# A change to a kernel

A Trainium2 kernel in Tile. Each change is traced through the code before it is run; then its result is given, and at the end why.

## The inputs

The reference program's inputs, by name, type and shape:

~~~text
L0_attn_inputs: float32 [8, 1024, 128]
L0_attn_ln_gamma: float32 [128]
L0_attn_ln_beta: float32 [128]
L0_attn_Wq: float32 [16, 16]
L0_attn_bq: float32 [16]
L0_attn_Wk: float32 [16, 16]
L0_attn_bk: float32 [16]
L0_attn_Wv: float32 [16, 16]
L0_attn_bv: float32 [16]
L0_attn_Wp: float32 [16, 16]
L0_attn_u_bias: float32 [8, 16]
L0_attn_v_bias: float32 [8, 16]
L0_attn_Wo: float32 [128, 128]
L0_attn_bo: float32 [128]
L0_ffn_Wr1: float32 [128, 64]
L0_ffn_br1: float32 [64]
L0_ffn_ln_scale: float32 [64]
L0_ffn_ln_bias: float32 [64]
L0_ffn_Wr2: float32 [64, 8]
L0_ffn_br2: float32 [8]
L0_ffn_W1: float32 [8, 128, 1024]
L0_ffn_b1: float32 [8, 1024]
L0_ffn_W2: float32 [8, 512, 128]
L0_ffn_b2: float32 [8, 128]
~~~

## The kernel

This version passes the check below. Parts that the changes do not touch are left out, as marked.

~~~python
import math
from contextlib import ExitStack
import numpy as np
import concourse.bass as bass
import concourse.bass_types as bass_types
import concourse.tile as tile
from concourse import mybir
from concourse.masks import make_identity
from concourse._compat import with_exitstack
F32 = mybir.dt.float32
BF16 = mybir.dt.bfloat16
I32 = mybir.dt.int32
AF = mybir.ActivationFunctionType
ALU = mybir.AluOpType
AX = mybir.AxisListType
PSUM = bass.MemoryType.PSUM
P = 128
NB, S, D = 8, 1024, 128
H, DH = 8, 16
HG = 4
NG = H // HG
NT = S // P
NTT = NB * NT
QB = 512
NQ = S // QB
TQ = QB // P
NE, FF = 8, 512
NFC = FF // P
DR = 64
BT = 256
HB = BT // P
WBUFS, XBUFS = 4, 7
NPAIR = 2 * NB * S
NBLK = NPAIR // BT + NE - 1
NB_A = NB - 2
# ... lines 36 to 38 left out
REG = NB * S + BT
KB = NB * S // BT
XW = D + 2
WW = 2 * FF + NFC * D + 2 * NFC + 1
SCALE = 1.0 / math.sqrt(D)
BIG = -1.0e30
PBUFS = 3
NRT = 2 * NT
ROUTES = {1: 0, 3: NRT, 5: 2 * NRT, 7: 3 * NRT}
C_PPAD, C_RPAD = 0, 256
C_BM, C_ONE, C_BLK = 768, 776, 777
C_END = 905
def _constants():
# ... lines 52 to 88 left out
    rev = np.tile(NE - np.arange(NE), (P, 1))
# ... lines 90 to 111 left out
def kernel_body(ctx: ExitStack, tc: tile.TileContext, a: dict, out: bass.AP):
# ... lines 113 to 115 left out
    keep = ctx.enter_context(tc.tile_pool(name="keep", bufs=1))
    dram = ctx.enter_context(tc.tile_pool(name="dram", bufs=1, space=bass.MemoryType.DRAM))
    xs = dram.tile([NE * REG + BT, XW], F32, name="xs")
    ys = dram.tile([NPAIR + NB2 * BT, D], F32, name="ys")
    xall = keep.tile([P, NTT, D], F32, name="xall")
    nc.sync.dma_start(xall[:, 0:NT, :], x_v[:, 0:NT, :])
    ident = keep.tile([P, P], F32, name="ident")
    make_identity(nc, ident)
    ones = keep.tile([P, P], F32, name="ones")
    nc.gpsimd.memset(ones, 1.0)
    wr1_sb = keep.tile([P, DR], F32, name="wr1_sb")
    wr2_sb = keep.tile([DR, NE], F32, name="wr2_sb")
    wr2h = keep.tile([DR, NE], F32, name="wr2h")
    lns = keep.tile([DR, 2], F32, name="lns")
    lt = keep.tile([P, P], F32, name="lt")
    rev = keep.tile([P, NE], F32, name="rev")
    rows_bc = keep.tile([P, DR + NE + D], F32, name="rows_bc")
    mv1 = keep.tile([P, NTT, 2], F32, name="mv1")
    mv2 = keep.tile([P, NTT, 2], F32, name="mv2")
    r1 = keep.tile([P, NTT], F32, name="r1")
    offs = keep.tile([P, NE], F32, name="offs")
    dsts = keep.tile([P, NTT, 2], I32, name="dsts")
    zero = keep.tile([P, HB * XW], F32, name="zero")
    onesb = keep.tile([P, P], BF16, name="onesb")
    nc.vector.memset(onesb, 1.0)
    ltb = keep.tile([P, P], BF16, name="ltb")
    wo_p = keep.tile([P, D], F32, name="wo_p")
    rxs = [keep.tile([P, QB], F32, name=f"rx{g}") for g in range(NG)]
    brow = keep.tile([P, 2, NBLK], I32, name="brow")
    yoff = keep.tile([P, NB2, HB], I32, name="yoff")
    base = keep.tile([P, 2, NE], F32, name="base")
    rem_a = keep.tile([P, NE], F32, name="rem_a")
    rk = ctx.enter_context(tc.tile_pool(name="rk", bufs=1))
    rk3 = ctx.enter_context(tc.tile_pool(name="rk3", bufs=3))
    inv = dram.tile([2, P, TQ * HG], F32, name="inv")
    rk2 = ctx.enter_context(tc.tile_pool(name="rk2", bufs=2))
    ps_ms = ctx.enter_context(tc.tile_pool(name="ps_ms", bufs=1, space=PSUM))
    def bank(name):
        return ps_ms.tile([P, QB], F32, name=name, tag="ms")
    outbox, sent, fetched, tails = [], [], [], []
    def apart(these, earlier):
        for i in these:
            for j in earlier:
                tc.declare_no_dep(i, j, reason="other rows")
    def late_scatter(scatter, k, n):
        ins = scatter(k, n).ins
        apart([ins], fetched + tails)
        sent.append(ins)
    def rsqrt(pool, r, var, eps, use=""):
        n = var.shape[1]
        v = pool.tile([P, NRT], F32, name="rs_v", tag=f"rs_v{use}")[:, 0:n]
        s = pool.tile([P, NRT], F32, name="rs_s", tag=f"rs_s{use}")[:, 0:n]
        nc.vector.tensor_scalar(v, var, float(eps), None, ALU.add)
        nc.vector.tensor_scalar(s.bitcast(I32), v.bitcast(I32), 1, None, ALU.logical_shift_right)
        yield -1
        nc.vector.tensor_scalar(r.bitcast(I32), s.bitcast(I32), -1.0, 1597463007.0, ALU.mult, ALU.add)
        yield -1
        for _ in range(3):
            nc.vector.tensor_tensor(s, r, r, ALU.mult)
            nc.vector.scalar_tensor_tensor(s, s, -0.5, v, ALU.mult, ALU.mult)
            yield -1
            nc.vector.scalar_tensor_tensor(r, s, 1.5, r, ALU.add, ALU.mult)
            yield -1
    def moments(pool, mv, src, n):
        st = pool.tile([P, 6], F32, name=f"st_{n}", tag="bnst")
        nc.vector.bn_stats(st, src)
        nc.vector.bn_aggr(mv[:, n, :], st)
    def col(mv, k):
        return mv[:, :, k:k + 1].rearrange("p n o -> p (n o)")
    xs_v = bass_types.dram_disjoint_views(xs, 2 * NTT)
# ... lines 186 to 188 left out
    with ExitStack() as at:
        apk = at.enter_context(tc.tile_pool(name="apk", bufs=2))
        acst = at.enter_context(tc.tile_pool(name="acst", bufs=1))
        sct = [at.enter_context(tc.tile_pool(name=f"ps_s{k}", bufs=1, space=PSUM)) for k in range(6)]
        ps_av = at.enter_context(tc.tile_pool(name="ps_av", bufs=1, space=PSUM))
        gb = acst.tile([P, 2], F32, name="gb")
        blk = acst.tile([P, P], F32, name="blk")
        nc.scalar.dma_start(blk, a["cst"][:, C_BLK:C_BLK + P])
        kus = [acst.tile([P, S], F32, name=f"ku{g}") for g in range(NG)]
        kls = [acst.tile([P, S + 1], F32, name=f"kl{g}") for g in range(NG)]
        for t in kls:
            nc.vector.memset(t[:, S:S + 1], 0.0)
        identb = acst.tile([P, P], BF16, name="identb")
        make_identity(nc, identb)
        mu = acst.tile([P, P + 1], BF16, name="mu")
# ... lines 204 to 206 left out
        wide = acst.tile([P, (2 * TQ - 1) * P], F32, name="wide")
# ... lines 208 to 212 left out
        blkb = acst.tile([P, P], BF16, name="blkb")
# ... lines 214 to 216 left out
        spl = [acst.tile([P, TQ, P], BF16, name=f"spl{k}") for k in range(2)]
        for t in spl:
            nc.vector.memset(t, 0.0)
        wv_p = acst.tile([P, HG, NG, DH], F32, name="wv_p")
        bv = acst.tile([P, 1], F32, name="bv")
        halfs = acst.tile([P, NG], F32, name="halfs")
        vas = [acst.tile([P, NT, HG, 3, DH], F32, name=f"va{k}") for k in range(2)]
# ... lines 224 to 227 left out
        wc = [acst.tile([P, 2, P], F32, name=f"wc{g}") for g in range(NG)]
        bias = [acst.tile([P, 2], F32, name=f"bias{g}") for g in range(NG)]
        with tc.tile_pool(name="setup", bufs=1) as sp:
            cst = sp.tile([P, C_BLK], F32, name="cst")
            nc.scalar.dma_start(cst, a["cst"][:, 0:C_BLK])
            small = sp.tile([DH, 4, DH], F32, name="small")
            for i, n in enumerate(("Wq", "Wk", "Wv", "Wp")):
                nc.scalar.dma_start(small[:, i, :], a[n])
            sb = sp.tile([DH, 3], F32, name="sb")
            for i, n in enumerate(("bq", "bk", "bv")):
                nc.scalar.dma_start(sb[:, i:i + 1], a[n].rearrange("(p o) -> p o", o=1))
            rep = sp.tile([DH, P], F32, name="rep")
            nc.scalar.dma_start(rep, a["rep"])
            uv = sp.tile([P, 2], F32, name="uv")
# ... lines 242 to 245 left out
            row = sp.tile([1, DR + NE + D], F32, name="row")
# ... lines 247 to 271 left out
            rp = sp.tile([P, 67], F32, name="rp")
# ... lines 273 to 279 left out
            def blocks(dst, i, h0, n):
                nc.vector.tensor_tensor(
                    dst,
                    rp[:, DH * i:DH * i + DH].unsqueeze(1).to_broadcast([P, n, DH]),
                    cst[:, C_BM + h0:C_BM + h0 + n].unsqueeze(2).to_broadcast([P, n, DH]),
                    ALU.mult,
                )
            wq_p = [sp.tile([P, HG, 32], F32, name=f"wq_p{g}") for g in range(NG)]
            wk_p = [sp.tile([P, HG, 32], F32, name=f"wk_p{g}") for g in range(NG)]
# ... lines 289 to 293 left out
            wq_b = sp.tile([P, H, DH], F32, name="wq_b")
            blocks(wq_b, 0, 0, H)
            wp_b = sp.tile([P, H, DH], F32, name="wp_b")
# ... lines 297 to 299 left out
            wqT = sp.tile([P, P], F32, name="wqT")
            nc.vector.tensor_copy(wqT, pt[:, 0:P])
            bcol = sp.tile([P, 2], F32, name="bcol")
            nc.vector.tensor_tensor(bcol, uv, rp[:, 64:65].to_broadcast([P, 2]), ALU.add)
            for g in range(NG):
# ... lines 305 to 308 left out
                gm = sp.tile([P, 2, P], F32, name=f"gm{g}")
# ... lines 310 to 320 left out
        ap1 = at.enter_context(tc.tile_pool(name="ap1", bufs=1))
        ap2 = at.enter_context(tc.tile_pool(name="ap2", bufs=2))
        app = at.enter_context(tc.tile_pool(name="app", bufs=PBUFS))
        blocks_ = [(b, g, qc) for b in range(NB) for g in range(NG) for qc in range(NQ)]
        units = [_units(qc) for qc in range(NQ)]
        NU = len(units[0])
        a_units = [("own", TQ - 1)] + [("oth", t) for t in range(TQ)] + [("dia", 0)] + [("own", t) for t in range(TQ - 1)]
        def flat(t):
            return t.rearrange("p j c -> p (j c)")
        def prepare(b):
            sl = slice(b * NT, (b + 1) * NT)
            for n in range(b * NT, (b + 1) * NT):
                moments(rk, mv1, xall[:, n, :], n)
                if n % 2:
                    yield
            var, var2 = col(mv1, 1)[:, sl], rk.tile([P, NT], F32, name=f"var2{b}", tag="var2")
            rb = rk.tile([P, NT], F32, name=f"rb{b}", tag="rb")
            yield from rsqrt(rk, r1[:, sl], var, 1e-5, "p")
            nc.vector.tensor_tensor(var2, r1[:, sl], r1[:, sl], ALU.mult)
            nc.vector.tensor_tensor(var2, var2, var, ALU.mult)
            yield
            yield from rsqrt(rk, rb, var2, 1e-5, "p")
            nc.vector.tensor_tensor(r1[:, sl], r1[:, sl], rb, ALU.mult)
            xn = ap1.tile([P, NT, D], F32, name=f"xn{b}", tag="xn")
            nc.gpsimd.tensor_tensor(xn, xall[:, sl, :], col(mv1, 0)[:, sl].unsqueeze(2).to_broadcast([P, NT, D]), ALU.subtract)
            nc.gpsimd.tensor_tensor(xn, xn, r1[:, sl].unsqueeze(2).to_broadcast([P, NT, D]), ALU.mult)
            yield
            nc.gpsimd.tensor_tensor(xall[:, sl, :], xall[:, sl, :], rows_bc[:, DR + NE:].unsqueeze(1).to_broadcast([P, NT, D]), ALU.add)
            xts[b] = xt = ap1.tile([P, S], F32, name=f"xT{b}", tag="xT")
# ... lines 350 to 356 left out
        def spare(name):
            return ap2.tile([P, 2, TQ, P], F32, name=name, tag="up")[:, 0].rearrange("p t c -> p (t c)")
        def keys(b, g, s):
            u, xt, kl, ku, bs = f"{b}_{g}", xts[b], kls[g], kus[g], bias[g]
            tbs = []
            for hf in range(NQ):
                tb = apk.tile([P, 2, QB], F32, name=f"tb{u}_{hf}", tag="tb")
                nc.sync.dma_start(tb, a["tab"][g][:, :, hf * QB:hf * QB + QB])
                tbs.append(tb)
            yield 8
            z = apk.tile([P, S + 1], F32, name=f"z{u}", tag="z")
            zu = apk.tile([P, S], F32, name=f"zu{u}", tag="zu")
            kt = ap1.tile([P, S], F32, name=f"kt{u}", tag="kt")
            s.update(zs=(z, zu), ks=(kl, ku))
            nc.vector.memset(z[:, S:S + 1], 0.0)
            yield
            for hf in range(NQ):
                c, tb = slice(hf * QB, hf * QB + QB), tbs[hf]
                for k, t in enumerate((z, kt)):
                    yield 0
                    pq = bank(f"pq{u}_{hf}_{k}")
                    nc.tensor.matmul(pq, lhsT=wc[g][:, k, :], rhs=xt[:, c], start=True, stop=True)
                    nc.vector.scalar_tensor_tensor(t[:, c], pq, bs[:, k:k + 1], tb[:, k, :], ALU.add, ALU.mult)
                    yield
                zs = spare(f"zs{u}_{hf}")
                nc.gpsimd.tensor_scalar(zs, kt[:, c], halfs[:, 1:2], None, ALU.mult)
                nc.gpsimd.tensor_tensor(z[:, c], z[:, c], zs, ALU.add)
            for j in range(HG):
                r, e = 32 * j, 32 * j + DH
                nc.sync.dma_start(kl[r:e, 0:S], kt[r:e, :])
                nc.sync.dma_start(ku[r:e, :], kt[r:e, :])
                nc.sync.dma_start(zu[r:e, :], z[r:e, 0:S])
                nc.sync.dma_start(zu[e:r + 32, :], z[e:r + 32, 1:S + 1])
            yield
        def values(b):
            xt, va = xts[b], vas[b % 2]
            vt = ap2.tile([P, S + 1], F32, name=f"vt{b}", tag="vt")
            for g in range(NG):
                state[b, g].update(vt=vt, va=va[:, :, :, g:g + 2, :])
            nc.vector.memset(vt[:, S:S + 1], 0.0)
            for hf in range(NQ):
                c = slice(hf * QB, hf * QB + QB)
                yield 0
                pv = bank(f"pv{b}_{hf}")
                nc.tensor.matmul(pv, lhsT=wv_p.rearrange("p j g d -> p (j g d)"), rhs=xt[:, c], start=True, stop=True)
                nc.scalar.activation(vt[:, c], pv, AF.Identity, bias=bv)
                yield
            for hf in range(NQ):
                yield 0
                pt = bank(f"vt{b}_{hf}")
                for n in range(TQ):
                    k = hf * QB + n * P
                    nc.tensor.transpose(pt[:, n * P:(n + 1) * P], vt[:, k:k + P], ident)
                to = va[:, hf * TQ:(hf + 1) * TQ].rearrange("p n j o d -> p (n j) o d")
                pt_ = pt.rearrange("p (m g d) -> p m g d", g=NG, d=DH)
                for g in range(NG):
                    nc.scalar.copy(to[:, :, 2 * g, :], pt_[:, :, g, :])
                yield
        def band(n):
            b, g, qc = blocks_[n]
            s, q0 = state[b, g], qc * QB
            pd = ap1.tile([P, QB], F32, name=f"pd{n}", tag="pd")
# ... lines 419 to 425 left out
            bs = ap3.tile([P, QB], F32, name=f"bs{n}", tag="bs")
# ... lines 427 to 435 left out
        def scores(k):
            return sct[k].tile([P, QB], F32, name=f"sc{k}", tag=f"sc{k}")
        def pieces_a(n, k):
            qc = blocks_[n][2]
            q0, o0 = qc * QB, (1 - qc) * QB
            kind, t = a_units[k]
            if kind == "dia":
                return [(1, q0 + t * P, q0 + t * P, P, t * P) for t in range(TQ)]
            if kind == "oth":
                return [(1 - qc, q0 + t * P, o0, QB, 0)]
            w = (t + 1) * P
            return [(0, q0 + t * P, q0, w, 0)] + ([(1, q0 + t * P, q0 + w, QB - w, w)] if t < TQ - 1 else [])
        def pieces_b(n, k):
            qc = blocks_[n][2]
            return [(up, kt * P, qc * QB + c0, c1 - c0, c0) for up, kt, c0, c1 in units[qc][k][0]]
# ... lines 451 to 466 left out
        def open_a(n, k):
            kind, t = a_units[k]
            return (kind, blocks_[n][2], t) == ("oth", 0, TQ - 1)
        def greatest(n, k, js, ps):
# ... lines 471 to 475 left out
            for j, p in zip(js, ps):
                if kind == "oth":
                    nc.vector.tensor_reduce(oth[:, t, j:j + 1], p, AX.X, ALU.max)
                else:
                    m0 = (TQ - 1 - t) * P
                    jk = ap1.tile([P, QB], F32, name=f"jk{n}_{k}_{j}", tag="jk")
                    nc.vector.tensor_tensor_reduce(jk, p, wide[:, m0:m0 + QB], 1.0, 3.0 * BIG,
                                                   ALU.add, ALU.max, own[:, t, j:j + 1])
        def copy_up(n, js, i, p, up):
            nc.scalar.copy(up[:, i].rearrange("p t c -> p (t c)"), p)
        def diagonal(n, js, up):
            nc.gpsimd.affine_select(out=up, in_=up, compare_op=ALU.is_ge, fill=BIG, base=-2,
                                    pattern=[[0, len(js)], [0, TQ], [1, P]], channel_multiplier=-1)
            yield
            nc.vector.tensor_reduce(mx[n][:, 3].rearrange("p t j -> p j t")[:, js[0]:js[0] + len(js), :], up, AX.X, ALU.max)
            yield
        def lower(n, j, p, first):
            r = slice(32 * j, 32 * j + 32)
            nc.tensor.matmul(p, lhsT=onesb[r, :], rhs=mts[n][r, :], start=first, stop=not first)
        def power(n, k, js, ps, between):
            if (n, k) not in pxs:
                pxs[n, k] = app.tile([P, HG, QB], F32, name=f"px{n}_{k}", tag="px")
            for j, p in zip(js, ps):
                nc.scalar.activation(pxs[n, k][:, j, :], p, AF.Exp)
                if between:
                    between.pop(0)()
        def cut(n, k):
            px = pxs[n, k]
            for up, c, lo, hi in units[blocks_[n][2]][k][1]:
                w = px[:, :, lo:hi]
                if up == 2:
                    nc.gpsimd.memset(px[0:1, :, lo:hi], 0.0)
                elif up:
                    nc.gpsimd.affine_select(out=w, in_=w, compare_op=ALU.is_ge, fill=0.0, base=c - P - 2 - lo,
                                            pattern=[[0, HG], [-1, hi - lo]], channel_multiplier=1)
                else:
                    nc.gpsimd.affine_select(out=w, in_=w, compare_op=ALU.is_ge, fill=0.0, base=0,
                                            pattern=[[0, HG], [1, hi - lo]], channel_multiplier=-1)
        def shifts(n):
            sp_ = spl[n % 2].rearrange("p t (j x) -> p t j x", x=32)
            most = ap2.tile([P, TQ, HG], F32, name=f"most{n}", tag="most")
# ... lines 517 to 525 left out
            pt = ps_ms.tile([P, QB], BF16, name=f"mt{n}", tag="ms")
            for t in range(TQ):
                nc.tensor.transpose(pt[:, t * P:(t + 1) * P], spl[n % 2][:, t, :], identb)
            mts[n] = ap3.tile([P, QB], BF16, name=f"mT{n}", tag="mT")
            nc.scalar.copy(mts[n], pt)
            yield
        def weigh(n, k, split):
            b, g, qc = blocks_[n]
            va, px = state[b, g]["va"], pxs.pop((n, k))
            if k == 0:
                avs[n] = ps_av.tile([P, QB], F32, name=f"av{n}", tag="av")
# ... lines 537 to 545 left out
        def beside(n):
# ... lines 547 to 551 left out
            eb = ap1.tile([P, QB], F32, name=f"eb{n}", tag="eb")
# ... lines 553 to 559 left out
        def close(n):
            b, g, qc = blocks_[n]
            cx = rk3.tile([P, QB], F32, name=f"cx{n}", tag="cx")
            nc.vector.tensor_tensor(cx, avs.pop(n), ebs.pop(n), ALU.add)
            sm = rk2.tile([P, TQ * HG], F32, name=f"sm{n}", tag="sm")
# ... lines 565 to 568 left out
            rd = rk2.tile([P, TQ * HG], F32, name=f"rd{n}", tag="rd")
# ... lines 570 to 598 left out
        def small(name, shape, u, dt=F32):
            return rk.tile([P] + shape, dt, name=f"{name}{u}", tag=name)
        def route(t0, late):
            u, sl, nt = f"{t0}", slice(t0, t0 + NRT), NRT
            quads = [range(k, k + TQ) for k in range(0, nt, TQ)]
            n_q = len(quads)
            w = [P, TQ, D]
            wh = [P, TQ, DR]
            rw = small("rw", [nt, XW], u)
            r2 = small("r2", [nt], u)
            yield from rsqrt(rk, r2, col(mv2, 1)[:, sl], 1e-5)
            def rows(q):
                qs = slice(t0 + q[0], t0 + q[-1] + 1)
                xn = rw[:, q[0]:q[-1] + 1, 0:D]
                nc.gpsimd.tensor_tensor(xn, xall[:, qs, :], col(mv2, 0)[:, qs].unsqueeze(2).to_broadcast(w), ALU.subtract)
                nc.gpsimd.tensor_tensor(xn, xn, r2[:, q[0]:q[-1] + 1].unsqueeze(2).to_broadcast(w), ALU.mult)
            hs = small("hs", [nt, DR], u)
            mvh = small("mvh", [nt, 2], u)
            xlTs, hTs, ths = {}, {}, {}
            def turned(q):
                pt = bank(f"yt{u}_{q[0]}")
                for i, n in enumerate(q):
                    nc.tensor.transpose(pt[:, i * P:(i + 1) * P], rw[:, n, 0:D], ident)
                xlTs[q] = rk2.tile([P, QB], F32, name=f"xlT{u}_{q[0]}", tag="xlT")
                nc.scalar.copy(xlTs[q], pt)
            def narrowed(q):
                ph = bank(f"ph{u}_{q[0]}")[:, 0:TQ * DR].rearrange("p (n k) -> p n k", k=DR)
                xlT = xlTs.pop(q)
                for i in range(TQ):
                    nc.tensor.matmul(ph[:, i, :], lhsT=xlT[:, i * P:(i + 1) * P], rhs=wr1_sb, start=True, stop=True)
                nc.vector.tensor_tensor(hs[:, q[0]:q[-1] + 1, :], ph, rows_bc[:, 0:DR].unsqueeze(1).to_broadcast(wh), ALU.add)
            rows(quads[0])
            yield
            rows(quads[1])
            yield
            for i in range(n_q + 2):
                if i < n_q:
                    yield 0
                    turned(quads[i])
                    if i + 2 < n_q:
                        rows(quads[i + 2])
                if i >= 2:
                    for n in quads[i - 2][0:2]:
                        moments(rk2, mvh, hs[:, n, :], n)
                yield
                if 1 <= i <= n_q:
                    yield 0
                    narrowed(quads[i - 1])
                if i >= 2:
                    for n in quads[i - 2][2:4]:
                        moments(rk2, mvh, hs[:, n, :], n)
                yield
            rh = small("rh", [nt], u)
            yield from rsqrt(rk, rh, col(mvh, 1), 1e-6)
            lg = small("lg", [nt, NE], u)
            def scaled(q):
                hq = hs[:, q[0]:q[-1] + 1, :]
                nc.gpsimd.tensor_tensor(hq, hq, col(mvh, 0)[:, q[0]:q[-1] + 1].unsqueeze(2).to_broadcast(wh), ALU.subtract)
                nc.gpsimd.tensor_tensor(hq, hq, rh[:, q[0]:q[-1] + 1].unsqueeze(2).to_broadcast(wh), ALU.mult)
            def turned2(q):
                pt = bank(f"ht{u}_{q[0]}")[0:DR, :]
                for i, n in enumerate(q):
                    nc.tensor.transpose(pt[:, i * P:(i + 1) * P], hs[:, n, :], ident)
                hTs[q] = hT = rk2.tile([DR, QB], F32, name=f"hT{u}_{q[0]}", tag="hT")
                if late:
                    nc.scalar.activation(hT, pt, AF.Gelu_apprx_tanh, bias=lns[:, 1:2], scale=lns[:, 0:1])
                    return
                nc.scalar.activation(hT, pt, AF.Identity, bias=lns[:, 1:2], scale=lns[:, 0:1])
                ths[q] = th = rk.tile([DR, QB], F32, name=f"th{u}_{q[0]}", tag="th")
                nc.gpsimd.tensor_tensor(th, hT, hT, ALU.mult)
                nc.gpsimd.tensor_scalar(th, th, 0.044715, 1.0, ALU.mult, ALU.add)
                nc.gpsimd.tensor_tensor(th, th, hT, ALU.mult)
            def logits(q):
                pl = bank(f"pl{u}_{q[0]}")[:, 0:TQ * NE].rearrange("p (n k) -> p n k", k=NE)
                hT = hTs.pop(q)
                for i in range(TQ):
                    nc.tensor.matmul(pl[:, i, :], lhsT=hT[:, i * P:(i + 1) * P], rhs=wr2_sb if late else wr2h, start=True, stop=True)
                nc.vector.tensor_tensor(lg[:, q[0]:q[-1] + 1, :], pl, rows_bc[:, DR:DR + NE].unsqueeze(1).to_broadcast([P, TQ, NE]), ALU.add)
            scaled(quads[0])
            yield
            for i in range(n_q + 2 - late):
                if i < n_q:
                    yield 0
                    turned2(quads[i])
                    if i + 1 < n_q:
                        scaled(quads[i + 1])
                if not late and 1 <= i <= n_q:
                    q = quads[i - 1]
                    nc.vector.scalar_tensor_tensor(hTs[q], ths.pop(q), 1.0, hTs[q], ALU.add, ALU.mult)
                yield
                k = i - 1
                if 0 <= k < n_q:
                    yield 0
                    logits(quads[k])
                if not late and i < n_q:
                    q = quads[i]
                    nc.scalar.activation(ths[q], ths[q], AF.Tanh, scale=0.7978845608028654)
                yield
            def over(t):
                return t.unsqueeze(2).to_broadcast([P, nt, NE])
            ex, tt = small("ex", [nt, NE], u), small("tt", [nt, NE], u)
            ss = [small(f"s{k}", [nt, NE], u) for k in range(2)]
# ... lines 701 to 707 left out
            def first(sel, src, m):
                nc.vector.tensor_reduce(m, src, AX.X, ALU.max)
                nc.vector.tensor_tensor(tt, src, over(m), ALU.is_equal)
                yield
                nc.vector.tensor_tensor(tt, tt, rev.unsqueeze(1).to_broadcast([P, nt, NE]), ALU.mult)
                nc.vector.tensor_reduce(top, tt, AX.X, ALU.max)
                yield
                nc.vector.tensor_tensor(sel, tt, over(top), ALU.is_equal)
                yield
# ... lines 717 to 741 left out
            for k in range(2):
# ... lines 743 to 746 left out
                nc.vector.tensor_copy(slot[:, :, k], top)
            def labels(k):
                nc.gpsimd.tensor_copy(rw[:, :, D:D + 1], ms[k].unsqueeze(2))
                nc.gpsimd.tensor_copy(rw[:, :, D + 1:XW].bitcast(I32), dsts[:, sl, k:k + 1])
            def scatter(k, n):
                return nc.gpsimd.indirect_dma_start(
                    xs_v[2 * (t0 + n) + k], bass.IndirectOffsetOnAxis(ap=slot[:, n, k:k + 1], axis=0), rw[:, n, :], None)
            if late:
                for k in range(2):
                    outbox.append(lambda k=k: labels(k))
                    outbox.extend(lambda k=k, n=n: late_scatter(scatter, k, n) for n in range(nt))
                return
            for k in range(2):
                labels(k)
                yield
                for n in range(nt):
                    scatter(k, n)
                    if n % 2:
                        yield
                if k == 0:
                    for _ in range(3):
                        yield
        def flat_of(tag, name, nb, m):
            t = rk2.tile([P, QB], F32, name=f"{tag}{name}", tag="xlT")
            return t[:, 0:nb * m].rearrange("p (i e) -> p i e", e=m)
        def blocks_of(nb, n, name):
# ... lines 773 to 776 left out
            yield
            nc.vector.tensor_scalar(tri, tri, 0.0, None, ALU.is_ge)
            nc.vector.tensor_tensor(tri, tri, n.unsqueeze(1).to_broadcast([P, m, m]), ALU.mult)
            yield
            ends = small(f"ends{name}", [m], "")
# ... lines 782 to 796 left out
        def tab(name, pattern, base=0, chan=0):
            t = rk.tile([P] + [c for _, c in pattern], F32, name=name, tag=name)
            nc.gpsimd.iota(t, pattern=pattern, base=base, channel_multiplier=chan, allow_small_or_imprecise_dtypes=True)
            return t
        def count(n, c, op, first):
            m = c.shape[1]
            st = rk2.tile([P, QB], F32, name=f"st{first}", tag="xlT")[:, 0:m * KB].rearrange("p (e k) -> p e k", k=KB)
            nc.gpsimd.iota(st, pattern=[[0, m], [BT, KB]], base=first * BT, channel_multiplier=0, allow_small_or_imprecise_dtypes=True)
            yield
            nc.vector.tensor_tensor(st, c.unsqueeze(2).to_broadcast([P, m, KB]), st, op)
            yield
            nc.vector.tensor_reduce(n, st, AX.X, ALU.add)
            yield
# ... lines 810 to 888 left out
        cxs, xts, state, bands, mx, mts, pxs, avs, ebs = {}, {}, {}, {}, {}, {}, {}, {}, {}
        groups = [(b, g) for b in range(NB) for g in range(NG)]
        ap3 = at.enter_context(tc.tile_pool(name="ap3", bufs=2))
        LAG_B, LAG_W = NU + 2, NU + 4
        total = len(blocks_) * NU
        last = total + LAG_W
        never = 2 * last
        side = []
        def add(slot, due, gap, make, *args):
            side.append((2 * slot, due, gap, make, args))
        for m, (b, g) in enumerate(groups):
            state[b, g] = {}
            t0 = 2 * NU * m
            if m > 0:
                if g == 0:
                    add(t0 - 3 * NU - 3, t0 - 9, 1, prepare, b)
                add(t0 - NU - 1, t0 - 2, 1, keys, b, g, state[b, g])
                if g == 0:
                    add(t0 - NU + 7, t0 + 6, 1, values, b)
        for n in range(len(blocks_)):
            t0 = NU * n
            add(t0 + 2, t0 + 6, 3, band, n)
            add(t0 + LAG_B + 2, t0 + LAG_B + 8, 1, beside, n)
        def run(gen):
            for _ in gen:
                pass
        with tc.manual_schedule():
            run(prepare(0))
            run(keys(0, 0, state[0, 0]))
            run(values(0))
            side.sort(key=lambda e: e[0])
            live, routes = [], []
            def aside(h, sparing):
                if routes and not any(e["due"] == never for e in live):
                    live.append(dict(due=never, next=h + 1, gap=1, gate=False, steps=routes.pop(0)))
                while side and side[0][0] <= h:
                    _, due, gap, make, args = side.pop(0)
                    live.append(dict(due=due, next=h, gap=gap, gate=False, steps=make(*args)))
                used = False
                more = 0 if h < 2 * (NU * 4 * NB_A) else 1 if h < 2 * total and not sparing else 3 if h >= 2 * total else 0
                waiting = sum(e["gate"] and e["next"] <= h for e in live)
                for e in sorted(live, key=lambda e: e["due"]):
                    while e["next"] <= h:
                        if e["gate"]:
                            if used or (sparing and waiting < 2 and h // 2 < e["due"] < never):
                                break
                            used, e["gate"] = True, False
                        did = next(e["steps"], "end")
                        if did is None and e["due"] == never and more > 0:
                            more -= 1
                            continue
                        if did == "end":
                            live.remove(e)
                            break
                        if did == 0:
                            e["gate"] = True
                        else:
                            e["next"] = h + (abs(did) if isinstance(did, int) else e["gap"])
            def now(t, lag):
                return divmod(t - lag, NU) if lag <= t < total + lag else None
            free, soon = [0, 1], [2, 3, 4, 5]
            begun = {}
            for t in range(last):
                ua, ub = now(t, 0), now(t, LAG_B)
                if ua and ua[1] == 0:
                    mx[ua[0]] = ap2.tile([P, 4, TQ, HG], F32, name=f"mx{ua[0]}", tag="mx")
                for half in range(2):
# ... lines 956 to 977 left out
                    if ua and a_units[ua[1]][0] == "dia":
                        up = ap2.tile([P, 2, TQ, P], F32, name=f"up{ua[0]}_{half}", tag="up")
# ... lines 980 to 995 left out
                    elif w:
                        run(av)
                        if w[1] == NU - 1:
                            cl = close(w[0])
                            next(cl)
                            live.append(dict(due=t + 8, next=2 * t + 3, gap=2 if t < last - NU else 1, gate=False, steps=cl))
                    if half == 1 and ua and ua[1] == NU - 1:
                        sh = shifts(ua[0])
                        next(sh)
                        live.append(dict(due=0, next=2 * t + 4, gap=1, gate=False, steps=sh))
                    aside(2 * t + half, half == 0)
            late = [e["steps"] for e in sorted(live, key=lambda e: e["due"])]
            assert not side and all(e["due"] < never for e in live)
    ys_v = bass_types.dram_disjoint_views(ys, NBLK * HB)
    wp = ctx.enter_context(tc.tile_pool(name="wp", bufs=WBUFS))
    xp = ctx.enter_context(tc.tile_pool(name="xp", bufs=XBUFS))
    f2 = ctx.enter_context(tc.tile_pool(name="f2", bufs=2))
    f3 = ctx.enter_context(tc.tile_pool(name="f3", bufs=3))
    f5 = ctx.enter_context(tc.tile_pool(name="f5", bufs=5))
    ps_h = ctx.enter_context(tc.tile_pool(name="ps_h", bufs=4, space=PSUM))
    ps_x = ctx.enter_context(tc.tile_pool(name="ps_x", bufs=1, space=PSUM))
    ps_y = ctx.enter_context(tc.tile_pool(name="ps_y", bufs=1, space=PSUM))
    ps_t = ctx.enter_context(tc.tile_pool(name="ps_t", bufs=1, space=PSUM))
    def fetch(to, src, k, i, most, n):
        row = nc.sync.value_load(brow[0:1, k, i:i + 1], min_val=0, max_val=most)
        rows = src[bass.ds(row, n), :]
        if n > P:
            rows = rows.rearrange("(p r) x -> p (r x)", p=P)
        return nc.sync.dma_start(to, rows).ins
    def fetch_rows(i):
        xb = xp.tile([P, HB, XW], F32, name=f"xb{i}", tag="xb")
        ins = fetch(xb.rearrange("p r x -> p (r x)"), xs, 1, i, NE * REG, BT)
        if i < NB1:
            apart([ins], sent + tails)
            fetched.append(ins)
        return xb
    def fetch_weights(i):
        wb = wp.tile([P, WW], F32, name=f"wb{i}", tag="wb")
        fetch(wb, a["wx"], 0, i, (NE - 1) * P, P)
        return wb
    def turn_in(i, xb):
        pt = ps_x.tile([P, BT], F32, name=f"xp{i}", tag="x")
        for k in range(HB):
            nc.tensor.transpose(pt[:, k * P:(k + 1) * P], xb[:, k, 0:D], ident)
        xt = f2.tile([P, BT], F32, name=f"xt{i}", tag="xt")
        nc.vector.tensor_copy(xt, pt)
        return xt
    W2_0, B1_0 = 2 * FF, 2 * FF + NFC * D
    B2_0 = B1_0 + 2 * NFC
    def hidden(i, wb, xt):
        gt = f2.tile([P, NFC, BT], F32, name=f"gt{i}", tag="gt")
        for c in range(NFC):
            ph = ps_h.tile([P, 2, BT], F32, name=f"h{i}_{c}", tag="h")
            nc.tensor.matmul(ph[:, 1, :], lhsT=wb[:, FF + c * P:FF + (c + 1) * P], rhs=xt, start=True, stop=True)
            nc.tensor.matmul(ph[:, 0, :], lhsT=wb[:, c * P:(c + 1) * P], rhs=xt, start=True, stop=True)
            gl = f3.tile([P, BT], F32, name=f"gl{i}_{c}", tag="gl")
            nc.scalar.activation(gl, ph[:, 1, :], AF.Gelu_apprx_tanh, bias=wb[:, B1_0 + NFC + c:B1_0 + NFC + c + 1])
            nc.vector.scalar_tensor_tensor(gt[:, c, :], ph[:, 0, :], wb[:, B1_0 + c:B1_0 + c + 1], gl, ALU.add, ALU.mult)
            beside_experts()
        return gt
    def result(i, wb, xb, gt):
        y = ps_y.tile([P, BT], F32, name=f"y{i}", tag="y")
        for c in range(NFC):
            nc.tensor.matmul(y, lhsT=wb[:, W2_0 + c * D:W2_0 + (c + 1) * D], rhs=gt[:, c, :], start=(c == 0), stop=(c == NFC - 1))
        yb = f2.tile([P, BT], F32, name=f"yb{i}", tag="yb")
        nc.scalar.activation(yb, y, AF.Identity, bias=wb[:, B2_0:B2_0 + 1])
        return i, xb, yb
    def send(i, xb, yb):
        pt = ps_t.tile([P, HB, D], F32, name=f"yp{i}", tag="t")
        for k in range(HB):
            nc.tensor.transpose(pt[:, k, :], yb[:, k * P:(k + 1) * P], ident)
        yo = f5.tile([P, HB, D], F32, name=f"yo{i}", tag="yo")
        nc.vector.tensor_tensor(yo, pt, xb[:, :, D:D + 1].to_broadcast([P, HB, D]), ALU.mult)
        to = f5.tile([P, HB], I32, name=f"to{i}", tag="to")
# ... lines 1070 to 1081 left out
    fin = ctx.enter_context(tc.tile_pool(name="fin", bufs=3))
    FT = NT // 2
    gathered, others = [], []
    def gather(n):
        yk = fin.tile([P, 2, FT, D], F32, name=f"yk{n}", tag="yk")
        for k in range(2):
            r0 = k * NB * S + n * FT * P
            ins = nc.sync.dma_start(yk[:, k], ys[r0:r0 + FT * P, :].rearrange("(n p) e -> p n e", p=P)).ins
            if n < NB_A * NT // FT:
                apart([ins], others)
                gathered.append(ins)
        return yk
    def finish(n, yk, eng):
        sl = slice(n * FT, (n + 1) * FT)
        eng.tensor_tensor(yk[:, 0], yk[:, 0], xall[:, sl, :], ALU.add)
        nc.vector.tensor_tensor(yk[:, 0], yk[:, 0], yk[:, 1], ALU.add)
        nc.scalar.dma_start(out_v[:, sl, :], yk[:, 0])
    def rest():
        for g in late:
            yield from g
        while routes:
            yield from routes.pop(0)
    steps, gate = rest(), [0]
    def beside_experts():
        gate[0] += 1
        if gate[0] > 0:
            did = next(steps, None)
            gate[0] = 0 if did is None else -2 if did == 0 else -2 * did
# ... lines 1110 to 1151 left out
def _expert_rows(w1, w2, b1, b2):
    w1, w2, b1, b2 = (np.asarray(v, np.float32) for v in (w1, w2, b1, b2))
    parts = [
        w1,
        w2.reshape(NE, NFC, P, D).transpose(0, 2, 1, 3).reshape(NE, P, NFC * D),
        b1.reshape(NE, 2 * NFC, P).transpose(0, 2, 1),
        b2[:, :, None],
    ]
    return np.concatenate(parts, axis=2).reshape(NE * P, WW)
_ATTN = ["inputs", "ln_gamma", "ln_beta", "Wq", "bq", "Wk", "bk", "Wv", "bv", "Wp", "u_bias", "v_bias", "Wo", "bo"]
_FFN = ["Wr1", "br1", "ln_scale", "ln_bias", "Wr2", "br2", "W1", "b1", "W2", "b2"]
def kernel(**inputs):
# ... lines 1164 to 1169 left out
    for n, v in given.items():
        v = np.ascontiguousarray(v)
        arrays[f"in_{n}"] = v
        aps[n] = nc.dram_tensor(f"in_{n}", v.shape, mybir.dt.from_np(v.dtype), kind="ExternalInput").ap()
    out = nc.dram_tensor("out_0", (NB, S, D), F32, kind="ExternalOutput").ap()
# ... lines 1175 to 1179 left out
~~~

## The check

Each version is built for the chip and then run in the instruction-level simulator with its race detector on. The run must end, and the outputs must be finite and agree with the reference within bounds. A version can fail by a data race, a semaphore race, a deadlock, NaN or inf, wrong values, a read of memory that it has not written, or a refusal by the build. The simulator fills memory that was never written with NaN and refuses most reads of bytes that still belong to an earlier tile. Tile gives a tile its slot at its first write; tiles of one tag take their slots in the order in which the code first writes them, while other ready work may be reordered; a deadlock over slots is found when the kernel is built.

## Change 1, to the kernel above

~~~diff
--- before.py
+++ after.py
@@ -161,21 +161,21 @@
         ins = scatter(k, n).ins
         apart([ins], fetched + tails)
         sent.append(ins)
-    def rsqrt(pool, r, var, eps, use=""):
+    def rsqrt(eng, pool, r, var, eps, use=""):
         n = var.shape[1]
         v = pool.tile([P, NRT], F32, name="rs_v", tag=f"rs_v{use}")[:, 0:n]
         s = pool.tile([P, NRT], F32, name="rs_s", tag=f"rs_s{use}")[:, 0:n]
         nc.vector.tensor_scalar(v, var, float(eps), None, ALU.add)
         nc.vector.tensor_scalar(s.bitcast(I32), v.bitcast(I32), 1, None, ALU.logical_shift_right)
-        yield -1
+        yield
         nc.vector.tensor_scalar(r.bitcast(I32), s.bitcast(I32), -1.0, 1597463007.0, ALU.mult, ALU.add)
-        yield -1
+        yield
         for _ in range(3):
-            nc.vector.tensor_tensor(s, r, r, ALU.mult)
-            nc.vector.scalar_tensor_tensor(s, s, -0.5, v, ALU.mult, ALU.mult)
-            yield -1
-            nc.vector.scalar_tensor_tensor(r, s, 1.5, r, ALU.add, ALU.mult)
-            yield -1
+            eng.tensor_tensor(s, r, r, ALU.mult)
+            eng.tensor_tensor(s, s, v, ALU.mult)
+            eng.tensor_scalar(s, s, -0.5, 1.5, ALU.mult, ALU.add)
+            eng.tensor_tensor(r, r, s, ALU.mult)
+            yield
     def moments(pool, mv, src, n):
         st = pool.tile([P, 6], F32, name=f"st_{n}", tag="bnst")
         nc.vector.bn_stats(st, src)
@@ -331,21 +331,21 @@
             sl = slice(b * NT, (b + 1) * NT)
             for n in range(b * NT, (b + 1) * NT):
                 moments(rk, mv1, xall[:, n, :], n)
-                if n % 2:
-                    yield
+                yield
             var, var2 = col(mv1, 1)[:, sl], rk.tile([P, NT], F32, name=f"var2{b}", tag="var2")
             rb = rk.tile([P, NT], F32, name=f"rb{b}", tag="rb")
-            yield from rsqrt(rk, r1[:, sl], var, 1e-5, "p")
-            nc.vector.tensor_tensor(var2, r1[:, sl], r1[:, sl], ALU.mult)
-            nc.vector.tensor_tensor(var2, var2, var, ALU.mult)
-            yield
-            yield from rsqrt(rk, rb, var2, 1e-5, "p")
-            nc.vector.tensor_tensor(r1[:, sl], r1[:, sl], rb, ALU.mult)
+            eng = nc.gpsimd if b else nc.vector
+            yield from rsqrt(eng, rk, r1[:, sl], var, 1e-5, "p")
+            eng.tensor_tensor(var2, r1[:, sl], r1[:, sl], ALU.mult)
+            eng.tensor_tensor(var2, var2, var, ALU.mult)
+            yield
+            yield from rsqrt(eng, rk, rb, var2, 1e-5, "p")
+            eng.tensor_tensor(r1[:, sl], r1[:, sl], rb, ALU.mult)
             xn = ap1.tile([P, NT, D], F32, name=f"xn{b}", tag="xn")
             nc.gpsimd.tensor_tensor(xn, xall[:, sl, :], col(mv1, 0)[:, sl].unsqueeze(2).to_broadcast([P, NT, D]), ALU.subtract)
             nc.gpsimd.tensor_tensor(xn, xn, r1[:, sl].unsqueeze(2).to_broadcast([P, NT, D]), ALU.mult)
             yield
-            nc.gpsimd.tensor_tensor(xall[:, sl, :], xall[:, sl, :], rows_bc[:, DR + NE:].unsqueeze(1).to_broadcast([P, NT, D]), ALU.add)
+            yield 2
             xts[b] = xt = ap1.tile([P, S], F32, name=f"xT{b}", tag="xT")
             for hf in range(NQ):
                 yield 0
@@ -354,6 +354,8 @@
                     nc.tensor.transpose(pt[:, n * P:(n + 1) * P], xn[:, hf * TQ + n, :], ident)
                 nc.scalar.activation(xt[:, hf * QB:(hf + 1) * QB], pt, AF.Identity, bias=gb[:, 1:2], scale=gb[:, 0:1])
                 yield
+            nc.gpsimd.tensor_tensor(xall[:, sl, :], xall[:, sl, :], rows_bc[:, DR + NE:].unsqueeze(1).to_broadcast([P, NT, D]), ALU.add)
+            yield
         def spare(name):
             return ap2.tile([P, 2, TQ, P], F32, name=name, tag="up")[:, 0].rearrange("p t c -> p (t c)")
         def keys(b, g, s):
@@ -606,7 +608,8 @@
             wh = [P, TQ, DR]
             rw = small("rw", [nt, XW], u)
             r2 = small("r2", [nt], u)
-            yield from rsqrt(rk, r2, col(mv2, 1)[:, sl], 1e-5)
+            eng = nc.vector if late else nc.gpsimd
+            yield from rsqrt(eng, rk, r2, col(mv2, 1)[:, sl], 1e-5)
             def rows(q):
                 qs = slice(t0 + q[0], t0 + q[-1] + 1)
                 xn = rw[:, q[0]:q[-1] + 1, 0:D]
@@ -632,24 +635,22 @@
             rows(quads[1])
             yield
             for i in range(n_q + 2):
-                if i < n_q:
-                    yield 0
-                    turned(quads[i])
-                    if i + 2 < n_q:
-                        rows(quads[i + 2])
-                if i >= 2:
-                    for n in quads[i - 2][0:2]:
+                for k in range(4):
+                    if k == 0 and i < n_q:
+                        yield 0
+                        turned(quads[i])
+                        if i + 2 < n_q:
+                            rows(quads[i + 2])
+                    if k == 2 and 1 <= i <= n_q:
+                        yield 0
+                        narrowed(quads[i - 1])
+                    if i >= 2:
+                        n = quads[i - 2][k]
                         moments(rk2, mvh, hs[:, n, :], n)
-                yield
-                if 1 <= i <= n_q:
-                    yield 0
-                    narrowed(quads[i - 1])
-                if i >= 2:
-                    for n in quads[i - 2][2:4]:
-                        moments(rk2, mvh, hs[:, n, :], n)
-                yield
+                    if k % 2 == 0 or i >= 2:
+                        yield
             rh = small("rh", [nt], u)
-            yield from rsqrt(rk, rh, col(mvh, 1), 1e-6)
+            yield from rsqrt(eng, rk, rh, col(mvh, 1), 1e-6)
             lg = small("lg", [nt, NE], u)
             def scaled(q):
                 hq = hs[:, q[0]:q[-1] + 1, :]
@@ -676,15 +677,19 @@
                 nc.vector.tensor_tensor(lg[:, q[0]:q[-1] + 1, :], pl, rows_bc[:, DR:DR + NE].unsqueeze(1).to_broadcast([P, TQ, NE]), ALU.add)
             scaled(quads[0])
             yield
+            scaled(quads[1])
+            yield
             for i in range(n_q + 2 - late):
                 if i < n_q:
                     yield 0
+                    if i + 2 < n_q:
+                        scaled(quads[i + 2])
                     turned2(quads[i])
-                    if i + 1 < n_q:
-                        scaled(quads[i + 1])
                 if not late and 1 <= i <= n_q:
                     q = quads[i - 1]
-                    nc.vector.scalar_tensor_tensor(hTs[q], ths.pop(q), 1.0, hTs[q], ALU.add, ALU.mult)
+                    th = ths.pop(q)
+                    nc.gpsimd.tensor_scalar(th, th, 1.0, None, ALU.add)
+                    nc.gpsimd.tensor_tensor(hTs[q], th, hTs[q], ALU.mult)
                 yield
                 k = i - 1
                 if 0 <= k < n_q:
@@ -756,16 +761,16 @@
                     outbox.append(lambda k=k: labels(k))
                     outbox.extend(lambda k=k, n=n: late_scatter(scatter, k, n) for n in range(nt))
                 return
-            for k in range(2):
-                labels(k)
-                yield
-                for n in range(nt):
-                    scatter(k, n)
-                    if n % 2:
+            def scatters():
+                for k in range(2):
+                    labels(k)
+                    yield
+                    for n in range(nt):
+                        scatter(k, n)
                         yield
-                if k == 0:
-                    for _ in range(3):
-                        yield
+                    if k == 0:
+                        yield 3
+            leaving.append(scatters())
         def flat_of(tag, name, nb, m):
             t = rk2.tile([P, QB], F32, name=f"{tag}{name}", tag="xlT")
             return t[:, 0:nb * m].rearrange("p (i e) -> p i e", e=m)
@@ -901,8 +906,8 @@
             t0 = 2 * NU * m
             if m > 0:
                 if g == 0:
-                    add(t0 - 3 * NU - 3, t0 - 9, 1, prepare, b)
-                add(t0 - NU - 1, t0 - 2, 1, keys, b, g, state[b, g])
+                    add(t0 - 3 * NU + 2, t0 - 9, 1, prepare, b)
+                add(t0 - NU - 1, t0 - 2 * NU, 1, keys, b, g, state[b, g])
                 if g == 0:
                     add(t0 - NU + 7, t0 + 6, 1, values, b)
         for n in range(len(blocks_)):
@@ -917,10 +922,12 @@
             run(keys(0, 0, state[0, 0]))
             run(values(0))
             side.sort(key=lambda e: e[0])
-            live, routes = [], []
+            live, routes, leaving = [], [], []
             def aside(h, sparing):
                 if routes and not any(e["due"] == never for e in live):
                     live.append(dict(due=never, next=h + 1, gap=1, gate=False, steps=routes.pop(0)))
+                while leaving:
+                    live.append(dict(due=never - 1, next=h + 1, gap=1, gate=False, steps=leaving.pop(0)))
                 while side and side[0][0] <= h:
                     _, due, gap, make, args = side.pop(0)
                     live.append(dict(due=due, next=h, gap=gap, gate=False, steps=make(*args)))
@@ -934,7 +941,7 @@
                                 break
                             used, e["gate"] = True, False
                         did = next(e["steps"], "end")
-                        if did is None and e["due"] == never and more > 0:
+                        if did is None and e["due"] >= never - 1 and more > 0:
                             more -= 1
                             continue
                         if did == "end":
@@ -1005,7 +1012,7 @@
                         live.append(dict(due=0, next=2 * t + 4, gap=1, gate=False, steps=sh))
                     aside(2 * t + half, half == 0)
             late = [e["steps"] for e in sorted(live, key=lambda e: e["due"])]
-            assert not side and all(e["due"] < never for e in live)
+            assert not side and all(e["due"] < never - 1 for e in live)
     ys_v = bass_types.dram_disjoint_views(ys, NBLK * HB)
     wp = ctx.enter_context(tc.tile_pool(name="wp", bufs=WBUFS))
     xp = ctx.enter_context(tc.tile_pool(name="xp", bufs=XBUFS))
~~~

### Trace

1. The diff, hunk by hunk.
   - `rsqrt` gains `eng`. Its three Newton trips become four ops on `eng`, and `yield -1` becomes `yield`. It touches `rs_v`, `rs_s` and `r`.
   - `prepare`: one yield per `moments`, `eng` is gpsimd for `b > 0`, an added `yield 2`, and the `xall` bias add moves to the end.
   - `route` start: `eng` is gpsimd unless `late`.
   - `route` middle loop is recut to `k in range(4)`: `hs`, `mvh`, bank tag `ms`.
   - `route` second loop: `scaled` runs two quads ahead, and the vector `scalar_tensor_tensor` on `ths`/`hTs` becomes two gpsimd ops. Tags `th` (pool `rk`) and `hT` (pool `rk2`).
   - Scatters move to a generator in `leaving`: tags `rw`, slot tiles, `xs`.
   - `add` slots for `prepare` and the due value of `keys`.
   - `aside`: `leaving` is drained, `more` also serves `never - 1`, and the closing assert is tighter.

2. `rsqrt` arithmetic. Old trip: s = r·r, s = -0.5·s·v, r = (s + 1.5)·r. New trip: s = r·r, s = s·v, s = -0.5·s + 1.5, r = r·s. Algebraically equal. The bit-trick lines stay on vector. The new gpsimd operands `r`, `s`, `v` are SBUF fp32, and the PSUM page's ban on GpSimd concerns only PSUM. Every printed call passes the new argument. Closed by `eng.tensor_tensor(r, r, s, ALU.mult)`.

3. Can `prepare(b)` be late for `keys(b, 0)`? `a_units` has 1 + 4 + 1 + 3 = 9 entries; taking NU = 9, b = 1 gives m = 2, t0 = 36, start slot 36 - 27 + 2 = 11, half-slot 22. Moments take 22 to 29, the first `rsqrt` 30 to 34, `var2` 35, the second `rsqrt` 36 to 40, `xn` 41, `yield 2` at 42. At 44 `xts[b]` is set and the gate is met. Half 44 is sparing and 22 < due 27, so the bank is taken about 45, then 47; the bias add follows about 48. `keys` starts at slot 26, half 52, then waits 8 and first uses a bank about 61. Its body reads `xts[b]` at 52, after 44. The order holds.

4. `xT` has one slot in `ap1`. The earlier `keys(b-1, 1)` starts at slot 8, half 16, reaches its matmuls about 25 and ends about 30. The new `xT` is first written about 45. No earlier reader is written after that. The late bias add changes `xall` after `xn` has read it; the close of batch 1 comes many slots later. Its reading lines (570 to 598) are left out, but the add is traced long before them.

5. Middle loop: i = 0 writes a transposed quad 0. i = 1 turns quad 1 and narrows quad 0. i = 2 takes moments of quad 0 rows k = 0..3, turns quad 2, narrows quad 1. i = 5 takes moments of quad 3, narrowed at i = 4. Each `hs` row is written before its moments, and `rw` quad i + 2 is written one or more steps before its transpose. This part is sound.

6. Scatters against the next route: can `rows(quads[0])` of the next route be written before the previous `rw` is read? `rw` has one slot. `scatters` takes about 1 + 16 + 1 (a wait of 3) + 1 + 16 steps, near 38 half-slots. A route takes 5 + 2 + 20 + 5 + 2 + 12 = 46 printed yields, plus the selection, whose lines are partly left out. Routes are triggered two batches apart, 8 blocks × 9 slots × 2 = 144 half-slots. Roughly 80 + 38 ends before 144. For the third route, `more` is 1 on odd halves and 3 in the tail, so the assert over `never - 1` has room. The estimate leaves a margin but is not exact, because of the left-out lines.

7. The second loop, tag `th`. The allocation is `ths[q] = th = rk.tile([DR, QB], F32, ..., tag="th")`, with `rk` opened at `bufs=1`: one slot. Trip i = 0: `turned2(quads[0])` writes th0 by `nc.gpsimd.tensor_tensor(th, hT, hT, ALU.mult)`, two more gpsimd ops follow, then `nc.scalar.activation(ths[q], ths[q], AF.Tanh, ...)` at the end of the trip. Nothing is owed yet.

8. Trip i = 1, in code order. `scaled(quads[3])` on gpsimd. `turned2(quads[1])`: PE transposes, ACT writes hT1, then gpsimd first-writes th1. That write needs the only `th` slot, so th0 must be released. After that in the code comes `th = ths.pop(q)` for quad 0, `nc.gpsimd.tensor_scalar(th, th, 1.0, None, ALU.add)` and `nc.gpsimd.tensor_tensor(hTs[q], th, hTs[q], ALU.mult)`: the last accesses of th0.

9. What did the old order do here? th1's first write stood before th0's last read there too, but the last read was `nc.vector.scalar_tensor_tensor(hTs[q], ths.pop(q), ...)`. Gpsimd waited for a vector instruction that depended only on the Tanh of th0 and on hT0. Vector could run it while gpsimd stood still, so the wait ended.

10. Now both sides of the wait are gpsimd instructions. With gpsimd kept in code order, th1's write waits for th0's release, the release waits for the add and multiply, and these stand behind th1's write in the same queue. The PSUM page of the Trainium skill states that the GpSimd queue is strict FIFO, so nothing on the chip lets the later pair pass. Trips 2 and 3 repeat the pattern; trip 4 has no new `th`.

11. Could the pair be moved ahead at build time? Its inputs are ready after the Tanh of trip 0, so a scheduler free to reorder gpsimd work could do it. However, this code runs inside `with tc.manual_schedule():`, whose name and careful half-slot placement point to the written order being kept per engine. Its exact behaviour is not printed, and that is the only escape. Routes 1, 3 and 5 all take this branch there, since `not late` guards it.

12. The other tile of the pair, `hT`, has two slots: at trip 2 hT2 needs hT0, last read by `logits(quads[0])` in trip 1. That wait is met by earlier code, so `hT` adds no second cycle.

13. Weighing. The arithmetic, the gpsimd operands, the `prepare` timing and the `xT` slot close. The scatter overlap is possible but seems to have room. The single `th` slot is met on the second trip of the first route and holds for any schedule that keeps gpsimd's code order. The forecast is a deadlock over slots, found when the kernel is built, unless the builder moves the add and multiply forward.

Verdict before the run: it deadlocks (chance of passing: 22 in 100).

### Result

The version deadlocked.

~~~text
DeadlockException: Deadlock detected!
Tile th0_4_6796 (needed by I-6797, InstTensorTensor from kernel.py::669) is waiting for a slot of tag 'th' of pool 'rk' (bufs=1); all of that tag's slots are held by th0_0_6703.
If the tiles on a line above must be live at the same time, raise bufs= for their tag or give some of them another tag.
  line 1182, in kernel: with tile.TileContext(nc) as tc:
~~~

## Trying a fix

Steps 8 to 10 found this fault. The message's waiting tile `th0_4` is quad 1's, its I-6797 the squaring in `turned2`, and its holder `th0_0` quad 0's tile. The add and multiply must be queued before that squaring, without another `th` slot.

~~~diff
--- before.py
+++ after.py
@@ -685,5 +685,4 @@
                     if i + 2 < n_q:
                         scaled(quads[i + 2])
-                    turned2(quads[i])
                 if not late and 1 <= i <= n_q:
                     q = quads[i - 1]
@@ -691,4 +690,6 @@
                     nc.gpsimd.tensor_scalar(th, th, 1.0, None, ALU.add)
                     nc.gpsimd.tensor_tensor(hTs[q], th, hTs[q], ALU.mult)
+                if i < n_q:
+                    turned2(quads[i])
                 yield
                 k = i - 1
~~~

Each old `th` now has its last read before the next one's first write, and its Tanh stands in the trip before, so gpsimd waits only for earlier work. `hT` keeps two slots, freed by `logits` one trip earlier. The yields and gates are unchanged, as is the `late` branch. The main risk is a second fault hidden by the first, likely in the moved scatters or the `prepare` and `keys` timing; it weighs moderately against a pass. Chance of passing: 82 in 100.

The patched version passed the check.

The run confirms that this order clears the slot wait and that no second fault showed in this check, though the patched version was not run on a chip. The patch cures the fault: each old `th` is used up before the next is written. It keeps the pair on gpsimd and gives up only placing `turned2` ahead of it. A second `th` slot would also clear this slot wait, but it is untested and its cost in SBUF may not fit.

## Why change 1 failed

A tile gets its slot at its first write, and the holder of a single-slot tag must be finished with first; the code and the message both rest on this rule. Before the change the same first write also preceded the last read, but that read was on vector. Vector could execute it while gpsimd waited, needing only the Tanh and `hTs[q]`.

On a chip. The build stops while the instructions are being ordered, so no program exists and nothing reaches a chip.

The trace in hindsight. Step 10 decided it, resting on steps 7 to 9, and these hold.

Step 11 guessed, from the name `tc.manual_schedule()`, that the written order is kept; the result settles that the builder did not move the pair ahead. Step 6 rested on left-out selection lines. Its scatter timing is unchanged in the patched version, so that doubt is closed for this check, as are the arithmetic and `prepare` timing of steps 2 to 4. Recounted, the 46 yields of step 6 agree with the code if the sixteen `yield 0` gates of the same printed parts are left out, which the step does not say. `a_units` has nine entries; that NU is 9, and so the 144 half-slots, is taken from them, because `_units` is left out.

To carry over. When the last use of a tile is moved to the engine that first writes the tile that needs its slot (with one slot, the next of its tag), check that the last use comes before that first write in the order which that engine keeps. Under `tc.manual_schedule()` the written order was not changed to help here.
